# A change to a kernel

A Trainium2 kernel in raw Bass. Each change is traced through the code before it is run; then its result is given, and at the end why.

## The inputs

From the reference program:

~~~python
kernel_name = 'mk_adaln_d1_jaxref_r8_7e01bd'
~~~

The reference program's inputs, by name, type and shape:

~~~text
L0_attn_x: float32 [16, 256, 256]
L0_attn_w_qkv: float32 [768, 256]
L0_attn_b_qkv: float32 [768]
L0_attn_w_o: float32 [256, 256]
L0_attn_b_o: float32 [256]
L0_ffn_router_w: float32 [8, 256]
L0_ffn_gate_w: float32 [8, 512, 256]
L0_ffn_up_w: float32 [8, 512, 256]
L0_ffn_down_w: float32 [8, 256, 512]
L0_c: float32 [16, 256]
L0_wmod: float32 [256, 1536]
~~~

## The kernel

This version passes the check below. Parts that the changes do not touch are left out, as marked.

~~~python
from contextlib import ExitStack
import concourse.bass as bass
from concourse import mybir
F32 = mybir.dt.float32
F16 = mybir.dt.float16
ALU = mybir.AluOpType
ACT = mybir.ActivationFunctionType
AX = mybir.AxisListType
P = 128
B, S, D = 16, 256, 256
H, HD = 16, 16
E, I = 8, 512
KD = D // P
TT = S // P
NT = B * TT
PAIRS = H // 2
GROUPS = H // 4
EPS = 1e-5
TOP_P = 0.9
GATE_MIN = 0.25
XS = 16.0
WS = 256.0
QS = XS / HD ** 0.5
SS = XS * XS
MAXK = 256.0
VW = 32
STACK = 3 * HD
EARLY = 2
LATE = E - EARLY
TB = 512
NB = B * S // TB
BT = TB // P
IJ = I // P
CHUNKS = EARLY * IJ
CLEARED = 4
GU_SCALE = XS * WS
WPIECE = 2 * KD * P
STAGED = 2 * KD * I + IJ * D
class Batch:
    def __init__(self, half, par):
        self.half, self.par = half, par
        self.n = 2 * half + par
    def at(self, d):
        p = self.par + d
        return Batch(self.half + p // 2, p % 2)
    @property
    def real(self):
        return not isinstance(self.n, int) or 0 <= self.n < B
def wait(engine, sem, value):
    if isinstance(value, int) and value <= 0:
        return
    engine.wait_ge(sem, value)
def adaln_block(nc, x, wqkv_t, bqkv_p, wo_t, b_o, router_t, gate_t, up_t, down_t, c_t, wmod, out):
    with ExitStack() as ctx:
        def sb(name, shape, dt=F32):
            return ctx.enter_context(nc.sbuf_tensor(name, shape, dt))
        def sem(name):
            return ctx.enter_context(nc.semaphore(name))
        bank = ctx.enter_context(nc.psum_tensor("bank", [P, 8, 512], F32))
# ... lines 60 to 124 left out
        before = sb("before", [P, TT, E, E])
# ... lines 126 to 129 left out
        sg_e = sb("sg_e", [P, S])
# ... lines 131 to 161 left out
        q_d = nc.dram_tensor("q_scratch", [2, 2, D, S], F16, kind="Internal").ap()
        k_d = nc.dram_tensor("k_scratch", [2, 2, D, S], F16, kind="Internal").ap()
        x1_d = nc.dram_tensor("residual", [B, S, D], F32, kind="Internal").ap()
        gates_d = nc.dram_tensor("gates_scratch", [2, B, D], F32, kind="Internal").ap()
        names = """c_in wmod_in wqkv_in wo_in bias_in bo_in bias_s_ready ident_ready tanhc_ready siluc_ready mod_done
# ... lines 167 to 173 left out
            tied_ready joined_ready weighed_ready cum_ready w_ready
            gu_in dn_in wgu_h wgu_l wdn_h wdn_l gu_done th_ready sg_ready hf_ready hidh_ready hidl_ready
            y_done acc_ready gb_in fin_mul fin_add out_done
            gue_done the_ready sge_ready hfe_ready hideh_ready hidel_ready ye_done x1f_in last_in last_mul last_add""".split()
        s = {n: sem(n) for n in names}
        x_in = [sem(f"x_in{p}") for p in range(2)]
# ... lines 180 to 183 left out
        def passes(w_hi, w_lo, a_hi, a_lo):
            return ((w_hi, a_hi), (w_hi, a_lo), (w_lo, a_hi))
        def early_bank(c, i):
            return 5 if c.real or i % 2 == 0 else 0
        def down_bank(c, e):
            return 7 if c.real else (4, 5)[e]
        def run_stage_one(engine, iteration, between={}):
            for n in range(-3, 4):
                if n in between:
                    between[n]()
                iteration(Batch(n // 2, n % 2))
            with engine.Fori(2, (B - 2) // 2) as half:
                iteration(Batch(half, 0))
                iteration(Batch(half, 1))
            for n in range(B - 2, B + 2):
                if n in between:
                    between[n]()
                iteration(Batch(n // 2, n % 2))
        def run_stage_two(engine, step, drain):
            def middle(e):
                with engine.Fori(0, NB // 2 - 1) as m:
                    step(e, 2 * m + 1, 1, before=(e, 2 * m))
                    step(e, 2 * m + 2, 0, before=(e, 2 * m + 1))
# ... lines 207 to 216 left out
        def _(sp):
# ... lines 218 to 224 left out
            def load_expert(e):
                for g, w in enumerate((gate_t, up_t)):
                    sp.dma_start(staged_gu[:, g * KD:(g + 1) * KD, :],
                                 w[bass.ds(e, 1)].rearrange("a (k p) i -> p (a k) i", p=P)).then_inc(s["gu_in"], 16)
                sp.dma_start(staged_dn.rearrange("p (j d) -> p j d", j=IJ),
                             down_t[bass.ds(e, 1)].rearrange("a (j p) d -> p (a j) d", p=P)).then_inc(s["dn_in"], 16)
            def store_gates():
                wait(sp, s["gates_ready"], 2)
                sp.dma_start(gates_d.rearrange("g b d -> b g d"), gate_r[:, :, :]).then_inc(s["gates_out"], 16)
            def load_first():
                wait(sp, s["consts_ready"], 4)
                load_expert(0)
            def iteration(c):
# ... lines 238 to 274 left out
                if c.real:
                    if isinstance(c.n, int) and c.n == 0:
                        wait(sp, s["gates_out"], 16)
                    wait(sp, s["gated_ready"], c.n)
                    sp.dma_start(ga_bc[:, :], gates_d[0, bass.ds(c.n, 1), :].rearrange("a d -> (a d)").partition_broadcast(P)).then_inc(s["ga_in"], 16)
            def load_next(e):
                wait(sp, s["wgu_h"], IJ * e)
                wait(sp, s["wgu_l"], IJ * e)
                wait(sp, s["wdn_h"], e)
                wait(sp, s["wdn_l"], e)
                load_expert(e)
# ... lines 286 to 290 left out
            def finish(blk):
                sp.dma_start(gb_bc[:, :, :].rearrange("p b d -> p (b d)"),
                             gates_d[1, bass.ds(2 * blk, 2), :].rearrange("b d -> (b d)").partition_broadcast(P)).then_inc(s["gb_in"], 16)
                sp.dma_start(x1f, x1_d[bass.ds(2 * blk, 2)].rearrange("b (t p) d -> p (b t) d", p=P)).then_inc(s["x1f_in"], 16)
                wait(sp, s["fin_add"], blk + 1)
                sp.dma_start(out[bass.ds(2 * blk, 2)].rearrange("b (t p) d -> p (b t) d", p=P),
                             fin).then_inc(s["out_done"], 16)
# ... lines 298 to 309 left out
        def _(pool):
# ... lines 311 to 323 left out
            def clear_acc():
                pool.wait_ge(s["mod_done"], 2)
                pool.wait_ge(s["siluc_ready"], 1)
                pool.wait_ge(s["wsplit_h"], 3)
                pool.wait_ge(s["wsplit_l"], 3)
                for q in range(CLEARED):
                    pool.memset(acc[:, q * NT // CLEARED:(q + 1) * NT // CLEARED, :].rearrange("p t d -> p (t d)"), 0.0).then_inc(s["acc_ready"], 1)
            def inverse_deviation(mv, ve, rs, mv_sem, ve_sem, rs_sem, n):
                pool.wait_ge(s[mv_sem], TT * (n + 1))
                pool.tensor_tensor(ve[:, :], mv[:, :, 1], eps[:, :], ALU.add).then_inc(s[ve_sem], 1)
                pool.wait_ge(s[ve_sem], n + 1)
                pool.tensor_tensor(rs[:, :], ve[:, :], halfpow[:, :], ALU.pow).then_inc(s[rs_sem], 1)
            def hidden_low(a, i):
                if a.real:
                    wait(pool, s["hideh_ready"], CHUNKS * a.n + i + 1)
                    pool.tensor_tensor(hid_el[:, i // IJ, i % IJ, :], hf_e[:, i % 2, :], hid_eh[:, i // IJ, i % IJ, :],
                                       ALU.subtract).then_inc(s["hidel_ready"], 1)
# ... lines 341 to 354 left out
                hidden_low(a, 2)
                if o.real:
                    wait(pool, s["ah_ready"], o.n + 1)
                    pool.tensor_tensor(al[:, :, :], aT[:, :, :], ah[:, :, :], ALU.subtract).then_inc(s["al_ready"], 1)
                hidden_low(a, 3)
                hidden_low(a, 4)
                if o.real:
                    wait(pool, s["proj_ready"], o.n + 1)
                    wait(pool, s["ga_in"], 16 * (o.n + 1))
                    pool.tensor_tensor(proj[:, :, :], proj[:, :, :], ga_bc[:, :].unsqueeze(1).to_broadcast([P, TT, D]),
                                       ALU.mult).then_inc(s["gated_ready"], 1)
                    wait(pool, s["gated_ready"], o.n + 1)
                    wait(pool, xr_in[o.par], 16 * (o.half + 1))
                    tile = xr[:, o.par, :, :]
                    pool.tensor_tensor(tile, tile, proj[:, :, :], ALU.add).then_inc(s["x1_ready"], 1)
                hidden_low(a, 5)
                if o.real:
                    inverse_deviation(mv2, ve2, rs2, "mv2_ready", "ve2_ready", "rs2_ready", o.n)
                hidden_low(a, 6)
                if m.real:
                    inverse_deviation(mv1, ve1, rs1, "mv1_ready", "ve1_ready", "rs1_ready", m.n)
                hidden_low(a, 7)
            run_stage_one(pool, iteration, {0: clear_acc})
            def finish(blk):
                pool.wait_ge(s["acc_ready"], CLEARED + BT * (NB * (E - 1) + blk + 1))
                pool.wait_ge(s["gb_in"], 16 * (blk + 1))
                wait(pool, s["out_done"], 16 * blk)
                for b in range(2):
                    pool.tensor_tensor(fin[:, TT * b:TT * (b + 1), :], acc[:, bass.ds(BT * blk + TT * b, TT), :],
                                       gb_bc[:, b, :].unsqueeze(1).to_broadcast([P, TT, D]), ALU.mult).then_inc(s["fin_mul"], 1)
                pool.wait_ge(s["x1f_in"], 16 * (blk + 1))
                pool.wait_ge(s["fin_mul"], 2 * (blk + 1))
                pool.tensor_tensor(fin, fin, x1f, ALU.add).then_inc(s["fin_add"], 1)
            finish(0)
            with pool.Fori(1, NB - 1) as blk:
                finish(blk)
        @block.scalar
        def _(act):
            act.wait_ge(s["c_in"], 16)
            act.activation(tanh_c[:, :, :], c32, ACT.Tanh, scale=0.5).then_inc(s["tanhc_ready"], 1)
            act.wait_ge(s["wqkv_in"], 16)
            act.activation(wq_h[:, :, :], wq32, ACT.Copy, scale=WS).then_inc(s["wsplit_h"], 1)
            act.wait_ge(s["wo_in"], 32)
            act.activation(wo_h[:, :, :], wo32, ACT.Copy, scale=WS).then_inc(s["wsplit_h"], 1)
            act.activation(wr_h[:, :, :], wr32, ACT.Copy, scale=WS).then_inc(s["wsplit_h"], 1)
            def modulated(dst, src, norm, n, done):
                for k in range(KD):
                    act.activation(dst[:, k, :], src[:, k, :], ACT.Identity, scale=modv[:, 2 * norm + 1, k, bass.ds(n, 1)],
                                   bias=modv[:, 2 * norm, k, bass.ds(n, 1)]).then_inc(s[done], 1)
            def split_gu(place, j):
                act.activation(gu_h[:, place, j, :].rearrange("p (g m) -> p g m", g=2 * KD), staged_gu[:, :, j * P:(j + 1) * P],
                               ACT.Copy, scale=WS).then_inc(s["wgu_h"], 1)
            def split_dn(place, e):
                act.wait_ge(s["dn_in"], 16 * (e + 1))
                act.activation(dn_h[:, place, :, :].rearrange("p j d -> p (j d)"), staged_dn, ACT.Copy, scale=WS).then_inc(s["wdn_h"], 1)
            def first_late(c, j):
                if isinstance(c.n, int) and c.n == B + 1:
                    if j == 0:
                        act.wait_ge(s["gu_in"], 32 * (EARLY + 1))
                        act.wait_ge(s["gue_done"], CHUNKS * (B - 1) + IJ)
                    split_gu(0, j)
            def tanh_piece(c, a, i):
                if a.real:
                    wait(act, s["gue_done"], CHUNKS * a.n + i + 1)
                    wait(act, s["sge_ready"], CHUNKS * a.n + i)
                    act.activation(th_e[:, :], bank[:, early_bank(c, i), 0:S], ACT.Tanh, scale=0.5 / GU_SCALE).then_inc(s["the_ready"], 1)
            def hidden_high(a, i):
                if a.real:
                    wait(act, s["hfe_ready"], CHUNKS * a.n + i + 1)
                    wait(act, s["ye_done"], TT * EARLY * a.n)
                    act.activation(hid_eh[:, i // IJ, i % IJ, :], hf_e[:, i % 2, :], ACT.Copy).then_inc(s["hideh_ready"], 1)
            def iteration(c):
                n, o, a = c.at(1), c.at(-1), c.at(-2)
                misc = [bank[:, 6 + i, :].rearrange("p (k s) -> p k s", k=2) for i in range(2)]
                def exponentials(pair):
                    if c.real:
                        wait(act, s["scT_done"], PAIRS * c.n + pair + 1)
                        if pair % 2 == 0:
                            wait(act, s["pv_done"], GROUPS * c.n + pair // 2 - 1)
                        r = 2 * (pair % 2)
                        act.activation(prob[:, pair // 2 % 2, r:r + 2, :, :].rearrange("p a b c -> p (a b c)"),
                                       bank[:, r:r + 2, :].rearrange("p a b -> p (a b)"),
                                       ACT.Exp, scale=1.0 / SS).then_inc(s["exp_done"], 1)
                def sums(half):
                    if c.real:
                        wait(act, s["pv_done"], GROUPS * c.n + 2 * (half + 1))
                        wait(act, s["tn_done"], TT * c.n)
                        act.activation(au[:, 2 * half:2 * half + 2, :].rearrange("p g s -> p (g s)"), bank[:, 4, :],
                                       ACT.Copy).then_inc(s["au_ready"], 1)
                tanh_piece(c, a, 0)
                if n.real:
                    if isinstance(n.n, int) and n.n == 0:
                        act.wait_ge(s["modv_ready"], 2)
                        act.wait_ge(s["bias_s_ready"], 3)
                    wait(act, s["t1_done"], n.n + 1)
                    wait(act, s["hl_ready"], n.n)
                    modulated(hT, misc[0], 0, n.n, "hT_ready")
                    wait(act, s["hT_ready"], 2 * (n.n + 1))
                    wait(act, s["vp_done"], n.n)
                    act.activation(hh[:, :, :], hT[:, :, :], ACT.Copy).then_inc(s["hh_ready"], 1)
                hidden_high(a, 0)
                tanh_piece(c, a, 1)
                hidden_high(a, 1)
                if n.real:
                    wait(act, s["qp_done"], n.n + 1)
                    wait(act, s["ql_ready"], n.n)
                    for m in range(2):
                        act.activation(q32[:, m, :], misc[1][:, m, :], ACT.Identity, scale=QS / GU_SCALE,
                                       bias=bias_s[:, m:m + 1]).then_inc(s["q32_ready"], 1)
                    wait(act, s["q32_ready"], 2 * (n.n + 1))
                    wait(act, s["scr_written"], 64 * n.n)
                    act.activation(qh[:, :, :], q32[:, :, :], ACT.Copy).then_inc(s["qh_ready"], 1)
                tanh_piece(c, a, 2)
                if n.real:
                    wait(act, s["kp_done"], n.n + 1)
                    wait(act, s["kl_ready"], n.n)
                    for m in range(2):
                        act.activation(k32[:, m, :], misc[0][:, m, :], ACT.Identity, scale=XS / GU_SCALE,
                                       bias=bias_s[:, 2 + m:3 + m]).then_inc(s["k32_ready"], 1)
                    wait(act, s["k32_ready"], 2 * (n.n + 1))
                    act.activation(kh[:, :, :], k32[:, :, :], ACT.Copy).then_inc(s["kh_ready"], 1)
                hidden_high(a, 2)
                tanh_piece(c, a, 3)
                if o.real:
                    wait(act, s["ta_done"], o.n + 1)
                    wait(act, s["al_ready"], o.n)
                    for k in range(KD):
                        act.activation(aT[:, k, :], misc[1][:, k, :], ACT.Identity, scale=XS,
                                       bias=bias_s[:, 4 + k:5 + k]).then_inc(s["aT_ready"], 1)
                    wait(act, s["aT_ready"], 2 * (o.n + 1))
                    wait(act, s["op_done"], o.n)
                    act.activation(ah[:, :, :], aT[:, :, :], ACT.Copy).then_inc(s["ah_ready"], 1)
                if n.real:
                    wait(act, s["vp_done"], n.n + 1)
                    wait(act, s["pv_done"], GROUPS * (n.n - 1))
                    if isinstance(n.n, int) and n.n < 2:
                        act.wait_ge(s["consts_ready"], 4)
                    for t in range(TT):
                        act.activation(vx[:, n.par, t, :, 0:HD], misc[0][:, t, :].rearrange("p (h d) -> p h d", h=H),
                                       ACT.Copy, scale=1.0 / GU_SCALE).then_inc(s["v_ready"], 1)
                hidden_high(a, 3)
                first_late(c, 0)
                tanh_piece(c, a, 4)
                hidden_high(a, 4)
                first_late(c, 1)
                tanh_piece(c, a, 5)
                hidden_high(a, 5)
                first_late(c, 2)
                if isinstance(c.n, int) and c.n == 1:
                    split_early(1)
                exponentials(0)
                exponentials(1)
                tanh_piece(c, a, 6)
                exponentials(2)
                hidden_high(a, 6)
                first_late(c, 3)
                exponentials(3)
                tanh_piece(c, a, 7)
                exponentials(4)
                sums(0)
                hidden_high(a, 7)
                exponentials(5)
                if o.real:
                    wait(act, s["t2_done"], o.n + 1)
                    wait(act, s["h2l_ready"], o.n)
                    modulated(h2T, misc[1], 1, o.n, "h2T_ready")
                exponentials(6)
                if o.real:
                    wait(act, s["h2T_ready"], 2 * (o.n + 1))
                    act.activation(h2h[:, :, bass.ds(S * o.n, S)], h2T[:, :, :], ACT.Copy).then_inc(s["h2h_ready"], 1)
                exponentials(7)
                sums(1)
                if isinstance(c.n, int) and c.n == B + 1:
                    act.wait_ge(s["ye_done"], TT * (EARLY * (B - 1) + 1))
                    split_dn(0, EARLY)
                if o.real:
                    wait(act, s["lsh_ready"], o.n + 1)
                    wait(act, s["rp_ready"], o.n)
                    act.activation(pexp[:, :, :], lsh[:, :, :], ACT.Exp, scale=1.0 / GU_SCALE).then_inc(s["pexp_ready"], 1)
            def split_early(e):
                act.wait_ge(s["gu_in"], 32 * (e + 1))
                for j in range(IJ):
                    split_gu(e, j)
                split_dn(e, e)
            run_stage_one(act, iteration, {0: lambda: split_early(0)})
            def step(e, blk, par, before, refill_gu=False, refill_dn=False):
                done = IJ * (NB * e + blk)
                for j in range(IJ):
                    wait(act, s["gu_done"], done + j + 1)
                    wait(act, s["sg_ready"], done + j - 1)
                    act.activation(th[j % 2], bank[:, 2 * (j % 2), :], ACT.Tanh, scale=0.5 / GU_SCALE).then_inc(s["th_ready"], 1)
                    wait(act, s["hf_ready"], done + j + 1)
                    act.activation(hid_h[:, par, j, :], hf[j % 2], ACT.Copy).then_inc(s["hidh_ready"], 1)
                    if refill_gu:
                        if j == 0:
                            act.wait_ge(s["gu_in"], 32 * (EARLY + e + 2))
                        split_gu(0, j)
                if refill_dn:
                    wait(act, s["y_done"], BT * NB * e)
                    split_dn(0, EARLY + e)
            run_stage_two(act, step, lambda e, blk, par: None)
        @block.vector
        def _(dve):
            dve.wait_ge(s["tanhc_ready"], 1)
            dve.scalar_tensor_tensor(out=silu_c[:, :, :], in0=tanh_c[:, :, :], scalar=1.0, in1=c32,
                                     op0=ALU.add, op1=ALU.mult).then_inc(s["siluc_ready"], 1)
            dve.wait_ge(s["bias_in"], 16)
            for first, scale in ((0, QS), (2, XS), (4, XS)):
                dve.tensor_scalar(bias_s[:, first:first + 2], bias_p[:, first:first + 2], scale, None,
                                  ALU.mult).then_inc(s["bias_s_ready"], 1)
            def split_gu(place, count, j):
                dve.wait_ge(s["wgu_h"], count)
                dve.scalar_tensor_tensor(out=gu_l[:, place, j, :].rearrange("p (g m) -> p g m", g=2 * KD),
                                         in0=staged_gu[:, :, j * P:(j + 1) * P], scalar=WS,
                                         in1=gu_h[:, place, j, :].rearrange("p (g m) -> p g m", g=2 * KD),
                                         op0=ALU.mult, op1=ALU.subtract).then_inc(s["wgu_l"], 1)
            def split_dn(place, e):
                dve.wait_ge(s["wdn_h"], e + 1)
                dve.scalar_tensor_tensor(out=dn_l[:, place, :, :].rearrange("p j d -> p (j d)"), in0=staged_dn, scalar=WS,
                                         in1=dn_h[:, place, :, :].rearrange("p j d -> p (j d)"),
                                         op0=ALU.mult, op1=ALU.subtract).then_inc(s["wdn_l"], 1)
            def split_expert(place, e):
                for j in range(IJ):
                    split_gu(place, IJ * e + j + 1, j)
                split_dn(place, e)
            def modulation_and_weights():
                dve.wait_ge(s["mod_done"], 1)
                made = bank[:, 6, 0:4 * KD * B].rearrange("p (l w n) -> p l w n", l=2, w=2)
                kept = modv[:, :, :, :].rearrange("p (l w) k b -> p l w (k b)", w=2)
                dve.tensor_scalar(kept[:, :, 0, :], made[:, :, 0, :], XS / 2, None, ALU.mult).then_inc(s["modv_ready"], 1)
# ... lines 585 to 612 left out
                even, odd = stats[:, :, 1:3], stats[:, :, 4:6]
                total, apart, apart2 = parts[:, :, 0:2], parts[:, :, 2], parts[:, :, 3]
                dve.tensor_tensor(total, even, odd, ALU.add).then_inc(halves_sem, 1)
                dve.tensor_tensor(apart, even[:, :, 0], odd[:, :, 0], ALU.subtract).then_inc(halves_sem, 1)
                wait(dve, halves_sem, 2 * (n + 1))
                dve.scalar_tensor_tensor(out=apart2, in0=apart, scalar=0.25, in1=apart, op0=ALU.mult, op1=ALU.mult).then_inc(parts_sem, 1)
                dve.tensor_scalar(mv[:, :, 0], total[:, :, 0], 0.5, None, ALU.mult).then_inc(mv_sem, 1)
                wait(dve, parts_sem, n + 1)
                dve.scalar_tensor_tensor(out=mv[:, :, 1], in0=total[:, :, 1], scalar=1.0 / D, in1=apart2,
                                         op0=ALU.mult, op1=ALU.add).then_inc(mv_sem, 1)
            def normalise(xn, mv, rs, done, src):
                for t in range(TT):
                    dve.tensor_scalar(xn[:, t, :], src[:, t, :], mv[:, t, 0:1], rs[:, t:t + 1], ALU.subtract, ALU.mult).then_inc(s[done], 1)
            def route_logits(o):
                wait(dve, s["rt_done"], o.n + 1)
                logits = bank[:, 6, 0:TT * E].rearrange("p (t e) -> p t e", t=TT)
                dve.tensor_reduce(lmax[:, :], logits, AX.X, ALU.max).then_inc(s["lmax_ready"], 1)
                wait(dve, s["lmax_ready"], o.n + 1)
                dve.tensor_tensor(lsh[:, :, :], logits, lmax[:, :].unsqueeze(2).to_broadcast([P, TT, E]),
                                  ALU.subtract).then_inc(s["lsh_ready"], 1)
            mine = rp[:, :, :].unsqueeze(3).to_broadcast([P, TT, E, E])
            other = rp[:, :, :].unsqueeze(2).to_broadcast([P, TT, E, E])
            def route_sum(a):
                wait(dve, s["pexp_ready"], a.n + 1)
                dve.tensor_reduce(psum_r[:, :], pexp[:, :, :], AX.X, ALU.add).then_inc(s["rsum_ready"], 1)
                wait(dve, s["rsum_ready"], a.n + 1)
                dve.reciprocal(prec[:, :], psum_r[:, :]).then_inc(s["prec_ready"], 1)
            def route_probabilities(a):
                wait(dve, s["prec_ready"], a.n + 1)
                dve.tensor_tensor(rp[:, :, :], pexp[:, :, :], prec[:, :].unsqueeze(2).to_broadcast([P, TT, E]),
                                  ALU.mult).then_inc(s["rp_ready"], 1)
            def route_order(a):
                wait(dve, s["rp_ready"], a.n + 1)
                dve.tensor_tensor(ties[:, :, :, :], other, mine, ALU.is_equal).then_inc(s["ties_ready"], 1)
                dve.tensor_tensor(before[:, :, :, :], other, mine, ALU.is_gt).then_inc(s["before_ready"], 1)
                wait(dve, s["ties_ready"], a.n + 1)
                dve.tensor_tensor(ties[:, :, :, :], ties[:, :, :, :], earlier[:, :, :].unsqueeze(1).to_broadcast([P, TT, E, E]),
                                  ALU.mult).then_inc(s["tied_ready"], 1)
            def route_join(a):
                wait(dve, s["before_ready"], a.n + 1)
                wait(dve, s["tied_ready"], a.n + 1)
                dve.tensor_tensor(before[:, :, :, :], before[:, :, :, :], ties[:, :, :, :], ALU.add).then_inc(s["joined_ready"], 1)
            def route_weigh(a):
                wait(dve, s["joined_ready"], a.n + 1)
                dve.tensor_tensor(ties[:, :, :, :], before[:, :, :, :], other, ALU.mult).then_inc(s["weighed_ready"], 1)
            def route_cumulate(a):
                wait(dve, s["weighed_ready"], a.n + 1)
                dve.tensor_reduce(cum[:, :, :], ties[:, :, :, :], AX.X, ALU.add).then_inc(s["cum_ready"], 1)
            def route_weights(a):
                wait(dve, s["cum_ready"], a.n + 1)
                dve.scalar_tensor_tensor(out=wts[:, bass.ds(TT * a.n, TT), :], in0=cum[:, :, :], scalar=TOP_P, in1=rp[:, :, :],
                                         op0=ALU.is_le, op1=ALU.mult).then_inc(s["w_ready"], 1)
            def gated_piece(c, a, i):
                if a.real:
                    wait(dve, s["the_ready"], CHUNKS * a.n + i + 1)
                    dve.scalar_tensor_tensor(out=sg_e[:, :], in0=th_e[:, :], scalar=1.0, in1=bank[:, early_bank(c, i), 0:S],
                                             op0=ALU.add, op1=ALU.mult).then_inc(s["sge_ready"], 1)
                    wait(dve, s["sge_ready"], CHUNKS * a.n + i + 1)
                    wait(dve, s["hidel_ready"], CHUNKS * a.n + i - 1)
                    dve.scalar_tensor_tensor(out=hf_e[:, i % 2, :], in0=sg_e[:, :], scalar=0.5 / GU_SCALE ** 2,
                                             in1=bank[:, early_bank(c, i), S:2 * S], op0=ALU.mult, op1=ALU.mult).then_inc(s["hfe_ready"], 1)
            def early_share(c, a, e):
                if a.real:
                    wait(dve, s["w_ready"], a.n + 1)
                    wait(dve, s["ye_done"], TT * (EARLY * a.n + e + 1))
                    wait(dve, s["acc_ready"], CLEARED + TT * (EARLY * a.n + e))
                    for t in range(TT):
                        tile = acc[:, bass.ds(TT * a.n + t, 1), :].rearrange("p a d -> p (a d)")
                        dve.scalar_tensor_tensor(out=tile, in0=bank[:, down_bank(c, e), t * D:(t + 1) * D],
                                                 scalar=wts[:, bass.ds(TT * a.n + t, 1), e:e + 1].rearrange("p a b -> p (a b)"),
                                                 in1=tile, op0=ALU.mult, op1=ALU.add).then_inc(s["acc_ready"], 1)
            def iteration(c):
                n, o, a, m = c.at(1), c.at(-1), c.at(-2), c.at(2)
                def maxima(c, pair):
                    if not c.real:
                        return
                    wait(dve, s["sc_done"], PAIRS * c.n + pair + 1)
                    if pair == 0:
                        wait(dve, s["nmt_done"], c.n)
                    r = 2 * (pair % 2)
                    dve.tensor_reduce(mx[:, :, :, pair].rearrange("p t o -> p o t"),
                                      bank[:, r:r + 2, :].rearrange("p o (t s) -> p o t s", t=TT),
                                      AX.X, ALU.max).then_inc(s["max_done"], 1)
                def first_late(j):
                    if isinstance(c.n, int) and c.n == B + 1:
                        split_gu(0, IJ * EARLY + j + 1, j)
                def route(*steps):
                    if a.real:
                        for step in steps:
                            step(a)
                route(route_sum)
                gated_piece(c, a, 0)
                route(route_probabilities)
                maxima(c, 2)
                if o.real:
                    wait(dve, s["ta_done"], o.n)
                    for t in range(TT):
                        heads = bank[:, 7 - t, :].rearrange("p (h w) -> p h w", h=H)
                        wait(dve, s["tn_done"], TT * o.n + t + 1)
                        dve.reciprocal(rec[:, t, :], heads[:, :, HD]).then_inc(s["rec_ready"], 1)
                    for t in range(TT):
                        heads = bank[:, 7 - t, :].rearrange("p (h w) -> p h w", h=H)
                        wait(dve, s["rec_ready"], TT * o.n + t + 1)
                        dve.tensor_tensor(at[:, t, :].rearrange("p (h d) -> p h d", h=H), heads[:, :, 0:HD],
                                          rec[:, t, :].unsqueeze(2).to_broadcast([P, H, HD]), ALU.mult).then_inc(s["at_ready"], 1)
                gated_piece(c, a, 1)
                maxima(c, 3)
                maxima(c, 4)
                gated_piece(c, a, 2)
                maxima(c, 5)
                route(route_order)
# ... lines 724 to 726 left out
                gated_piece(c, a, 4)
                first_late(0)
                route(route_join)
                if c.real:
# ... lines 731 to 740 left out
                gated_piece(c, a, 5)
                first_late(1)
                route(route_cumulate)
                if m.real:
# ... lines 745 to 747 left out
                if c.real:
                    early_share(c, a, 0)
                if isinstance(c.n, int) and c.n == 1:
                    split_expert(1, 1)
                if o.real:
                    wait(dve, s["x1_ready"], o.n + 1)
                    statistics(bn2, parts2, mv2, 2, xr[:, o.par, :, :], o.n)
                gated_piece(c, a, 6)
                first_late(2)
                if not c.real:
                    gated_piece(c, a, 7)
                    first_late(3)
                if o.real:
                    wait(dve, s["rs2_ready"], o.n + 1)
# ... lines 762 to 770 left out
                if o.real:
                    wait(dve, s["h2h_ready"], o.n + 1)
                    dve.tensor_tensor(h2l[:, :, bass.ds(S * o.n, S)], h2T[:, :, :], h2h[:, :, bass.ds(S * o.n, S)],
                                      ALU.subtract).then_inc(s["h2l_ready"], 1)
                if isinstance(c.n, int) and c.n == -1:
                    gates()
                    split_expert(0, 0)
                maxima(n, 0)
                if isinstance(c.n, int) and c.n == B + 1:
                    split_dn(0, EARLY)
                early_share(c, a, 1)
                if o.real:
# ... lines 783 to 785 left out
            def add_share(e, blk, t):
                done = BT * (NB * e + blk) + t
                wait(dve, s["y_done"], done + 1)
                tile = acc[:, bass.ds(BT * blk + t, 1), :].rearrange("p a d -> p (a d)")
                dve.scalar_tensor_tensor(out=tile, in0=bank[:, 4 + t, 0:D],
                                         scalar=wts[:, bass.ds(BT * blk + t, 1), bass.ds(EARLY + e, 1)].rearrange("p a b -> p (a b)"),
                                         in1=tile, op0=ALU.mult, op1=ALU.add).then_inc(s["acc_ready"], 1)
            def step(e, blk, par, before, refill_gu=False, refill_dn=False):
                done = IJ * (NB * e + blk)
                for j in range(IJ):
# ... lines 796 to 805 left out
                    if refill_gu:
                        split_gu(0, IJ * (EARLY + e + 1) + j + 1, j)
                if refill_dn:
                    split_dn(0, EARLY + e)
            def drain(e, blk, par):
                dve.wait_ge(s["last_in"], 32)
                for t in range(BT):
                    add_share(e, blk, t)
                    tile = acc[:, BT * blk + t, :]
                    wait(dve, s["acc_ready"], CLEARED + NT * (E - 1) + BT * blk + t + 1)
                    dve.tensor_tensor(tile, tile, gbl[:, t // TT, :], ALU.mult).then_inc(s["last_mul"], 1)
                    wait(dve, s["last_mul"], t + 1)
                    dve.tensor_tensor(tile, tile, x1l[:, t, :], ALU.add).then_inc(s["last_add"], 1)
            run_stage_two(dve, step, drain)
        @block.tensor
        def _(pe):
# ... lines 822 to 837 left out
            def product(dst, weights, moving, pieces, count=None):
                terms = [pair for k in range(pieces) for pair in passes(*weights(k), *moving(k))]
                for i, (w, a) in enumerate(terms):
                    mm = pe.matmul(dst, w, a, start=(i == 0), stop=(i == len(terms) - 1))
                return mm
            def iteration(c):
                n, o, a = c.at(1), c.at(-1), c.at(-2)
                def gate_up_piece(i):
                    if a.real:
                        e, j = i // IJ, i % IJ
                        wait(pe, s["wgu_l"], i + 1)
                        if i == 0:
                            wait(pe, s["h2h_ready"], a.n + 1)
                            wait(pe, s["h2l_ready"], a.n + 1)
                        spare = early_bank(c, i) != 5
                        wait(pe, s["hfe_ready"], CHUNKS * a.n + i - (0 if c.real or i == 0 else 1))
                        if spare:
                            wait(pe, s["exp_done"], PAIRS * B)
                        elif i == 0 and not o.real:
                            wait(pe, s["acc_ready"], CLEARED + TT * EARLY * a.n)
                        tokens = bass.ds(S * a.n, S)
                        for g in range(2):
                            mm = product(bank[:, early_bank(c, i), g * S:(g + 1) * S],
                                         lambda k: (gu_h[:, e, j, (g * KD + k) * P:(g * KD + k + 1) * P],
                                                    gu_l[:, e, j, (g * KD + k) * P:(g * KD + k + 1) * P]),
                                         lambda k: (h2h[:, k, tokens], h2l[:, k, tokens]), KD)
                        mm.then_inc(s["gue_done"], 1)
                def early_down(e, t):
                    if a.real:
                        if t == 0:
                            wait(pe, s["wdn_l"], e + 1)
                            wait(pe, s["hidel_ready"], CHUNKS * a.n + IJ * (e + 1))
                            if not c.real:
                                wait(pe, s["au_ready"], 2 * B)
                            elif e > 0 and o.real:
                                wait(pe, s["h2T_ready"], 2 * (o.n + 1))
                            else:
                                wait(pe, s["nm_ready"], c.n + 1)
                            wait(pe, s["acc_ready"], CLEARED + TT * (EARLY * a.n + (e if c.real else 0)))
                        mm = product(bank[:, down_bank(c, e), t * D:(t + 1) * D],
                                     lambda j: (hid_eh[:, e, j, t * P:(t + 1) * P], hid_el[:, e, j, t * P:(t + 1) * P]),
                                     lambda j: (dn_h[:, e, j, :], dn_l[:, e, j, :]), IJ)
                        mm.then_inc(s["ye_done"], 1)
                def scores(c, pair):
                    if not c.real:
                        return
                    if pair == 0:
                        wait(pe, stack_in[c.par], 12 * 16 * (c.half + 1))
# ... lines 886 to 895 left out
                    mm.then_inc(s["sc_done"], 1)
                def scores_transposed(pair):
                    if not c.real:
                        return
                    if pair == 0:
                        wait(pe, nm_in[c.par], 32 * (c.half + 1))
                    if pair < 2:
                        wait(pe, s["max_done"], PAIRS * c.n + PAIRS - 1 + pair)
                    else:
                        wait(pe, s["exp_done"], PAIRS * c.n + pair - 1)
                    for t in range(TT):
                        for odd in range(2):
                            rows = slice(64 * odd, 64 * odd + STACK + 1)
                            mm = pe.matmul(bank[:, 2 * (pair % 2) + odd, t * S:(t + 1) * S],
                                           kst[rows, c.par, pair, t * P:(t + 1) * P], qst[rows, c.par, pair, :],
                                           start=True, stop=True)
                    mm.then_inc(s["scT_done"], 1)
                def weighted_values(group):
                    if not c.real:
                        return
                    wait(pe, s["exp_done"], PAIRS * c.n + 2 * (group + 1))
                    if group == 0:
                        wait(pe, s["v_ready"], TT * (c.n + 1))
                    if group % 2 == 0:
                        wait(pe, s["au_ready"], 2 * c.n + group // 2)
                    for t in range(TT):
                        for i in range(4):
                            mm = pe.matmul(bank[VW * i:VW * (i + 1), 4, (group % 2) * S:(group % 2 + 1) * S],
                                           vx[:, c.par, t, 4 * group + i, :], prob[:, group % 2, i, t, :],
                                           start=(t == 0), stop=(t == TT - 1), skip_group_check=True,
                                           tile_position=(0, VW * i))
                    mm.then_inc(s["pv_done"], 1)
                def transpose_tiles(which, src, done):
                    for k in range(KD):
                        for t in range(TT):
                            mm = pe.transpose(bank[:, which, k * S + t * P:k * S + (t + 1) * P], src[:, t, k * P:(k + 1) * P], ident[:, :])
                    mm.then_inc(s[done], 1)
                def ln1_transposed():
                    if n.real:
                        if isinstance(c.n, int) and c.n < 2:
                            wait(pe, s["v_ready"], TT * n.n)
                        wait(pe, s["lsh_ready"], c.n - 1)
                        wait(pe, s["xn1_ready"], TT * (n.n + 1))
                        transpose_tiles(6, xn1, "t1_done")
# ... lines 940 to 953 left out
                def q_or_k(which):
                    if n.real:
                        done, piece = (("qp_done", 0), ("kp_done", 2))[which]
                        wait(pe, s["hh_ready"], n.n + 1)
                        wait(pe, s["hl_ready"], n.n + 1)
                        if isinstance(n.n, int) and n.n == 0:
                            wait(pe, s["wsplit_l"], 3)
                            wait(pe, s["gr_ready"], 1)
# ... lines 962 to 973 left out
                def attention_transposed():
                    if o.real:
                        wait(pe, s["at_ready"], TT * (o.n + 1))
                        if n.real:
                            wait(pe, s["q32_ready"], 2 * (n.n + 1))
                        transpose_tiles(7, at, "ta_done")
                def v():
                    if n.real:
                        wait(pe, s["k32_ready"], 2 * (n.n + 1))
                        for t in range(TT):
                            mm = product(bank[:, 6, t * D:(t + 1) * D],
                                         lambda k: (hh[:, k, t * P:(t + 1) * P], hl[:, k, t * P:(t + 1) * P]),
                                         lambda k: (wq_h[:, k, 2 * D:3 * D], wq_l[:, k, 2 * D:3 * D]), KD)
                        mm.then_inc(s["vp_done"], 1)
                def maxima_transposed():
                    if c.real:
                        wait(pe, s["max_done"], PAIRS * (c.n + 1))
                        if o.real:
                            wait(pe, s["aT_ready"], 2 * (o.n + 1))
                        elif n.real:
                            wait(pe, s["q32_ready"], 2 * (n.n + 1))
                        for t in range(TT):
                            mm = pe.transpose(bank[0:H, 7, t * P:(t + 1) * P],
                                              mx[:, t, :, :].rearrange("p o s -> p (o s)"), ident[:, :])
                        mm.then_inc(s["nmt_done"], 1)
                def output_projection():
                    if o.real:
                        wait(pe, s["ah_ready"], o.n + 1)
                        wait(pe, s["al_ready"], o.n + 1)
                        if n.real:
                            wait(pe, s["v_ready"], TT * (n.n + 1))
                        for t in range(TT):
                            mm = product(bank[:, 6, t * D:(t + 1) * D],
                                         lambda k: (ah[:, k, t * P:(t + 1) * P], al[:, k, t * P:(t + 1) * P]),
                                         lambda k: (wo_h[:, k, :], wo_l[:, k, :]), KD)
                        mm.then_inc(s["op_done"], 1)
                def ln2_transposed():
                    if o.real:
                        wait(pe, s["xn2_ready"], TT * (o.n + 1))
                        if c.real:
                            wait(pe, s["nm_ready"], c.n + 1)
                        if c.real and a.real:
                            wait(pe, s["acc_ready"], CLEARED + TT * (EARLY * a.n + 1))
                        transpose_tiles(7, xn2, "t2_done")
                def router():
                    if o.real:
                        wait(pe, s["h2h_ready"], o.n + 1)
                        wait(pe, s["h2l_ready"], o.n + 1)
                        for t in range(TT):
                            tokens = bass.ds(S * o.n + t * P, P)
                            mm = product(bank[:, 6, t * E:(t + 1) * E],
                                         lambda k: (h2h[:, k, tokens], h2l[:, k, tokens]),
                                         lambda k: (wr_h[:, k, :], wr_l[:, k, :]), KD)
                        mm.then_inc(s["rt_done"], 1)
                gate_up_piece(0)
                ln1_transposed()
                scores(c, 2)
                attention_by_token(0)
                scores(c, 3)
                attention_by_token(1)
                gate_up_piece(1)
                scores(c, 4)
                q_or_k(0)
                gate_up_piece(2)
                scores(c, 5)
                q_or_k(1)
                attention_transposed()
                gate_up_piece(3)
                scores(c, 6)
                v()
                scores(c, 7)
                gate_up_piece(4)
                output_projection()
                maxima_transposed()
                gate_up_piece(5)
                if not c.real and a.real:
                    gate_up_piece(6)
                    gate_up_piece(7)
                    early_down(0, 0)
                    early_down(0, 1)
                    ln2_transposed()
                    early_down(1, 0)
                    early_down(1, 1)
                    router()
                    return
                early_down(0, 0)
                early_down(0, 1)
                scores_transposed(0)
                scores_transposed(1)
                gate_up_piece(6)
                scores_transposed(2)
                weighted_values(0)
                scores_transposed(3)
                gate_up_piece(7)
                scores_transposed(4)
                weighted_values(1)
                scores_transposed(5)
                ln2_transposed()
                scores_transposed(6)
                weighted_values(2)
                scores_transposed(7)
                early_down(1, 0)
                scores(n, 0)
                early_down(1, 1)
                router()
                weighted_values(3)
                scores(n, 1)
            run_stage_one(pe, iteration)
            def gate_up(e, blk, j, first):
                done = IJ * (NB * e + blk)
                if first:
                    wait(pe, s["wgu_l"], IJ * (EARLY + e) + j + 1)
                wait(pe, s["hf_ready"], done + j - 1)
                tokens = bass.ds(TB * blk, TB)
                for g in range(2):
                    mm = product(bank[:, 2 * (j % 2) + g, :],
                                 lambda k: (gu_h[:, 0, j, (g * KD + k) * P:(g * KD + k + 1) * P],
                                            gu_l[:, 0, j, (g * KD + k) * P:(g * KD + k + 1) * P]),
                                 lambda k: (h2h[:, k, tokens], h2l[:, k, tokens]), KD)
                mm.then_inc(s["gu_done"], 1)
            def down(e, blk, par, t):
                done = BT * (NB * e + blk)
                if t == 0:
                    wait(pe, s["wdn_l"], EARLY + e + 1)
                    wait(pe, s["hidl_ready"], IJ * (NB * e + blk + 1))
                wait(pe, s["acc_ready"], CLEARED + NT * EARLY + done + t + 1 - BT)
                mm = product(bank[:, 4 + t, 0:D],
                             lambda j: (hid_h[:, par, j, t * P:(t + 1) * P], hid_l[:, par, j, t * P:(t + 1) * P]),
                             lambda j: (dn_h[:, 0, j, :], dn_l[:, 0, j, :]), IJ)
                mm.then_inc(s["y_done"], 1)
            def step(e, blk, par, before, refill_gu=False, refill_dn=False):
                for j in range(IJ):
                    gate_up(e, blk, j, first=(before is None or refill_dn))
                    if before is not None:
                        down(*before, 1 - par, j)
                if before is None:
                    pe.wait_ge(s["lsh_ready"], B)
                    pe.wait_ge(s["acc_ready"], CLEARED + NT * EARLY)
            def drain(e, blk, par):
                for t in range(BT):
                    down(e, blk, par, t)
            pe.wait_ge(s["hfe_ready"], CHUNKS * B)
            run_stage_two(pe, step, drain)
def kernel(**inputs):
    import numpy as np
    import concourse.bacc as bacc
    from concourse.bass_utils import run_bass_kernel_spmd
    t = lambda name: np.asarray(inputs[name])
    arrays = {
        "x": t("L0_attn_x"),
        "wqkv_t": t("L0_attn_w_qkv").T,
        "bqkv_p": t("L0_attn_b_qkv").reshape(6, P).T,
# ... lines 1126 to 1136 left out
    args = [nc.dram_tensor(k, v.shape, mybir.dt.from_np(v.dtype), kind="ExternalInput").ap() for k, v in arrays.items()]
    out = nc.dram_tensor("out", (B, S, D), F32, kind="ExternalOutput").ap()
    adaln_block(nc, *args, out)
    r = run_bass_kernel_spmd(nc, [arrays], core_ids=[0])
    return r.results[0]["out"]
~~~

## The check

Each version is built for the chip and then run in the instruction-level simulator with its race detector on. The run must end, and the outputs must be finite and agree with the reference within bounds. A version can fail by a data race, a semaphore race, a deadlock, NaN or inf, wrong values, a read of memory that it has not written, or a refusal by the build. The simulator fills memory that was never written with NaN and refuses most reads of bytes that still belong to an earlier tile. The race detector takes semaphore waits and drains, with what follows from them, as order. Queue order serves between TensorE's matmuls and transposes, except in the row-tile case below; on another engine it does not order a compute instruction's write after an earlier compute instruction's read, whatever the distance. It also counts as data races, when nothing orders them, two engines on one PSUM bank and 32-partition quadrant, reads included; two matmuls from different row tiles of one tiling mode into one bank and quadrant; and two Pool instructions in which different Q7 cores both read or both write the same 16 partitions, the cores being counted from each operand's start partition. A wait on an engine's compute instruction covers its earlier compute instructions. Most reads of SBUF or PSUM bytes last written under another tensor's name are refused, padding included.

## Change 1, to the kernel above

~~~diff
--- before.py
+++ after.py
@@ -407,12 +407,11 @@
             def split_dn(place, e):
                 act.wait_ge(s["dn_in"], 16 * (e + 1))
                 act.activation(dn_h[:, place, :, :].rearrange("p j d -> p (j d)"), staged_dn, ACT.Copy, scale=WS).then_inc(s["wdn_h"], 1)
-            def first_late(c, j):
-                if isinstance(c.n, int) and c.n == B + 1:
-                    if j == 0:
-                        act.wait_ge(s["gu_in"], 32 * (EARLY + 1))
-                        act.wait_ge(s["gue_done"], CHUNKS * (B - 1) + IJ)
-                    split_gu(0, j)
+            def first_late(j):
+                if j == 0:
+                    act.wait_ge(s["gu_in"], 32 * (EARLY + 1))
+                    act.wait_ge(s["gue_done"], CHUNKS * (B - 1) + IJ)
+                split_gu(0, j)
             def tanh_piece(c, a, i):
                 if a.real:
                     wait(act, s["gue_done"], CHUNKS * a.n + i + 1)
@@ -441,6 +440,17 @@
                         wait(act, s["tn_done"], TT * c.n)
                         act.activation(au[:, 2 * half:2 * half + 2, :].rearrange("p g s -> p (g s)"), bank[:, 4, :],
                                        ACT.Copy).then_inc(s["au_ready"], 1)
+                if isinstance(c.n, int) and c.n == B + 1:
+                    tanh_piece(c, a, 0)
+                    for i in range(1, CHUNKS):
+                        tanh_piece(c, a, i)
+                        hidden_high(a, i - 1)
+                        if i > IJ - 1:
+                            first_late(i - IJ)
+                    hidden_high(a, CHUNKS - 1)
+                    act.wait_ge(s["ye_done"], TT * (EARLY * (B - 1) + 1))
+                    split_dn(0, EARLY)
+                    return
                 tanh_piece(c, a, 0)
                 if n.real:
                     if isinstance(n.n, int) and n.n == 0:
@@ -493,13 +503,10 @@
                         act.activation(vx[:, n.par, t, :, 0:HD], misc[0][:, t, :].rearrange("p (h d) -> p h d", h=H),
                                        ACT.Copy, scale=1.0 / GU_SCALE).then_inc(s["v_ready"], 1)
                 hidden_high(a, 3)
-                first_late(c, 0)
                 tanh_piece(c, a, 4)
                 hidden_high(a, 4)
-                first_late(c, 1)
                 tanh_piece(c, a, 5)
                 hidden_high(a, 5)
-                first_late(c, 2)
                 if isinstance(c.n, int) and c.n == 1:
                     split_early(1)
                 exponentials(0)
@@ -507,13 +514,12 @@
                 tanh_piece(c, a, 6)
                 exponentials(2)
                 hidden_high(a, 6)
-                first_late(c, 3)
                 exponentials(3)
+                exponentials(4)
                 tanh_piece(c, a, 7)
-                exponentials(4)
+                exponentials(5)
                 sums(0)
                 hidden_high(a, 7)
-                exponentials(5)
                 if o.real:
                     wait(act, s["t2_done"], o.n + 1)
                     wait(act, s["h2l_ready"], o.n)
@@ -524,9 +530,6 @@
                     act.activation(h2h[:, :, bass.ds(S * o.n, S)], h2T[:, :, :], ACT.Copy).then_inc(s["h2h_ready"], 1)
                 exponentials(7)
                 sums(1)
-                if isinstance(c.n, int) and c.n == B + 1:
-                    act.wait_ge(s["ye_done"], TT * (EARLY * (B - 1) + 1))
-                    split_dn(0, EARLY)
                 if o.real:
                     wait(act, s["lsh_ready"], o.n + 1)
                     wait(act, s["rp_ready"], o.n)
@@ -665,6 +668,7 @@
             def gated_piece(c, a, i):
                 if a.real:
                     wait(dve, s["the_ready"], CHUNKS * a.n + i + 1)
+                    wait(dve, s["hfe_ready"], CHUNKS * a.n + i)
                     dve.scalar_tensor_tensor(out=sg_e[:, :], in0=th_e[:, :], scalar=1.0, in1=bank[:, early_bank(c, i), 0:S],
                                              op0=ALU.add, op1=ALU.mult).then_inc(s["sge_ready"], 1)
                     wait(dve, s["sge_ready"], CHUNKS * a.n + i + 1)
@@ -1064,10 +1068,10 @@
                 scores_transposed(2)
                 weighted_values(0)
                 scores_transposed(3)
+                scores_transposed(4)
                 gate_up_piece(7)
-                scores_transposed(4)
+                scores_transposed(5)
                 weighted_values(1)
-                scores_transposed(5)
                 ln2_transposed()
                 scores_transposed(6)
                 weighted_values(2)
~~~

### Trace

1. Hunks in order.
 - ACT `first_late` loses its `c` test. It touches `staged_gu`, `gu_h[:, 0, j]`, `wgu_h`.
 - ACT `iteration` gets a separate path with `return` for c.n == 17. It touches `th_e`, `hid_eh`, `gu_h`, `dn_h`, PSUM banks 0 and 5, and the_ready, hideh_ready, wgu_h, wdn_h.
 - Three hunks remove the `first_late(c, 0..3)` calls. `exponentials(4)` moves ahead of `tanh_piece(7)`, and `exponentials(5)` ahead of `sums(0)`. Buffers: `prob`, banks 0-5.
 - The tail split_dn block is removed from the common path.
 - DVE `gated_piece` gains a wait on hfe_ready.
 - PE moves `scores_transposed(4)` before `gate_up_piece(7)` and `scores_transposed(5)` before `weighted_values(1)`.

2. The early return: what does it skip at c.n = 17? c = Batch(8,1); n = 18 and o = 16 are not real; a = 15 is real. Every skipped block is under `n.real`, `o.real`, `c.real` or `c.n == 1`, so none would have issued anything. The tail wait `ye_done >= 2*(2*15+1) = 62` and `split_dn(0, 2)` are repeated inside the new path. All four old `first_late(c, ·)` calls are gone, and the new ones use j = i-4 = 0..3. wgu_h still receives 4 increments and wdn_h one.

3. ACT order at 17 is now t0, t1, h0, t2, h1, t3, h2, t4, h3, f0, t5, h4, f1, t6, h5, f2, t7, h6, f3, h7, split_dn. Formerly h(i-1) came before t(i). Because h(i-1) waits for `hfe_ready >= 120+i`, that order also made `the_ready` for piece i imply that hf of piece i-1 was finished. DVE writes `sg_e` for piece i, and the hf instruction of piece i-1 reads `sg_e`. Does anything still order them? For c not real, PE waits only for `120 + i - 1`, so gue_done covers pieces up to i-2 and t(i) requires only `sge_ready >= 120+i`. The new DVE line `wait(dve, s["hfe_ready"], CHUNKS * a.n + i)` supplies exactly this: at i = 1 it waits for 121, the increment of piece 0's hf; at i = 7, for 127. At i = 0 it waits for 120, the previous batch's last piece. The read is complete before `sg_e` is rewritten.

4. Can that added wait hang? The increment it needs comes from an earlier DVE instruction, already issued at any i. For the first real a, n = 0 and i = 0, the value is 0 and the helper returns. Only DVE's hf instruction increments hfe_ready, so no other increment can satisfy it.

5. Is there a bank conflict from the new overlap at 17? t(i) may now run while DVE reads bank `early_bank(i-1)` for hf of i-1. Even pieces use 5 and odd pieces use 0, so t(i) and hf(i-1) are always on different banks. t0 is on bank 5; piece 7 of c = 16 was on bank 0, and PE's piece 0 waits for hfe_ready 120 anyway. PE writing piece i+1 into bank(i-1) waits for `hfe_ready >= 120 + i`, which covers hf(i-1), and hf(i-1) follows sg(i-1) and t(i-1). `th_e` is rewritten by t(i) only after sg(i-1), by the sge_ready wait.

6. `hf_e` slots at 17: gated(i) writes slot i%2 after `hidel_ready >= 120+i-1`, covering the low part of pieces up to i-2. That low part waited for hideh, so both ACT and Pool have read the slot. For i = 2 this needs h0; ACT issues h0 before t2. For i = 7 it needs h5; ACT issues h5 before t7. No cycle.

7. Does `first_late` race or deadlock at its later place? f0 comes after t4 and h3. It waits for gu_in 96 and gue_done 124, the end of pieces 0..3, which read place 0. PE reaches piece 3 on hfe_ready 122. DVE runs gated(4), then its `first_late(0)` waiting for wgu_h 9. f0 needs h3, which needs hfe_ready 124 (gated 3), and DVE has issued that earlier; the call for gated 3 is in left-out lines 724-726, where piece 3 must fall between 2 and 4 since the_ready and hfe_ready count in order. Then t5 needs sge 125, gated 4, also earlier. DVE f1 needs ACT f1, after h4 (hfe 125). DVE f2 follows gated(6); ACT f2 needs h5 (hfe 126). DVE gated(7) needs t7, which follows ACT f2. DVE f3 follows gated(7); ACT f3 needs h6 (hfe 127). Every dependency points backward. PE pieces 4..7 use place 1, with counts below 9 on wgu_l, long met.

8. Last part of 17: h7 needs hfe 128, issued by DVE's gated(7) before its `first_late(3)`. Then ye_done 62 needs `early_down(0, 0..1)`, whose wait is hidel 124, reached by Pool after h3. PE's bank-4 wait on acc_ready is for batch 14's shares, unchanged. DVE `split_dn(0, EARLY)` waits for wdn_h 3 before `early_share(c, a, 1)`. ACT's split_dn does not wait for that share. `dn_h[:, 0]` is rewritten after both tokens of expert 0 have been multiplied. The load of expert 2 is in left-out lines, but its printed `load_next` waits are met by the two early experts.

9. Middle trip c = 5 with the PE and ACT reorder. PE: scT3, scT4, gate7, scT5, wv1, ln2, scT6. ACT: e3, e4, t7, e5, sums(0), h7, modulated, e6.
 - scT4 waits for exp_done 40+3 = 43, i.e. e2 has read banks 0-1. e4 waits for scT_done 45 and pv_done 21, i.e. wv0 has read `prob[:, 0]`.
 - gate7 waits for hfe_ready 8*3+7 = 31 (piece 6). DVE's gated 6 needs t6 and earlier Pool work; none of it needs scT5 or wv1.
 - t7 waits for gue_done 32, from gate7, which precedes scT5 on PE. No cycle.
 - scT5 waits for exp_done 44, e3, already before t7 on ACT. It writes banks 2-3, which e3 has read.
 - e5 waits for scT_done 46. It writes `prob[:, 0, 2:4]`, whose reader wv0 was covered by e4's wait, passed earlier on this queue.
 - wv1 waits for exp_done 44 and reads `prob[:, 1]`; e6 overwrites that only after pv_done 22. sums(0) waits for the same 22 before reading bank 4. wv2 waits for au_ready 11.
 - scT6 waits for exp_done 45, e4, issued before t7. scT7 waits for 46, e5.

10. Row tiles: odd = 0 uses rows from 0 into banks 0 or 2; odd = 1 uses rows from 64 into banks 1 or 3. The swap never puts different row tiles in one bank. gate7 writes bank 5 with full rows, and wv1 writes bank 4 in column tiles. The zero-region rule for first matmuls in the Trainium skill's PSUM page clears a bank's quadrants: wv1's start clears bank-4 bits, but wv0's accumulation is already closed, as before.

11. ln2 and h7: ln2 waits on xn2_ready, nm_ready and acc_ready of expert 0's share. DVE lines 762-770, holding piece 7 for real c and xn2, are left out. Whichever comes first, gated 7 needs only t7 (after gate7, before ln2 on PE) and hidel 30 (Pool's hidden_low(5)). rs2 needs statistics, issued before gated 6. h7 behind e5 waits for scT5, which depends on nothing from h7. `early_down(1, 0)`, which needs hidel 32, is after scT7, and e5, e6 do not wait for it.

12. Ends of the range. At c = 0 and 1, a is not real, so t7 and gate7 vanish; scT4 at c = 0 waits for exp_done 3, scT5 for 4. At c = 15 the counts are those of step 9 shifted. At c = 16 ACT keeps h(i-1) before t(i) and PE takes its unchanged branch, with exp_done 128 needed for bank 0; ACT has issued all 128 at c = 15.

13. Weighing: the riskiest new access is DVE's rewrite of `sg_e` at c.n = 17, with t(i) ahead of h(i-1). It is closed by `wait(dve, s["hfe_ready"], CHUNKS * a.n + i)`. The score reorder retains matching waits on both queues, and no operand, shape or value changes. The remaining doubt is in left-out DVE lines. A pass is forecast.

Verdict before the run: it passes the check (chance of passing: 92 in 100).

### Result

The version passed the check.

## Why change 1 passed

A near version failed with a data race:

~~~text
RaceCondition: Single-core race (core 0)
WRITE(sg_e) without proper synchronization with prior op READ(sg_e) which is DVE instruction #1040, but this WRITE is only synchronized with DVE instructions through #1039.
Prior Instruction I-3755 : DVE TensorScalarPtr wait:S[hidel_ready]>=119 out=[dt.float32@hf_e_set:[[512, 128], [1, 256]]] in=[dt.float32@sg_e_set:[[256, 128], [1, 256]], 0.000000029802322387695313, dt.float32@bank_set+2816:[[4096, 128], [1, 256]]] op0=AluOpType.mult reverse0=False op1=AluOpType.mult reverse1=False apply_transpose=False is_tensor_scalar_addr=False is_scalar_tensor_tensor=True is_tensor_tensor_scan=False negate_second_output=False  update:S[hfe_ready]++1
[cut]
~~~

From that version to this one:

~~~diff
--- before.py
+++ after.py
@@ -669,4 +669,5 @@
                 if a.real:
                     wait(dve, s["the_ready"], CHUNKS * a.n + i + 1)
+                    wait(dve, s["hfe_ready"], CHUNKS * a.n + i)
                     dve.scalar_tensor_tensor(out=sg_e[:, :], in0=th_e[:, :], scalar=1.0, in1=bank[:, early_bank(c, i), 0:S],
                                              op0=ALU.add, op1=ALU.mult).then_inc(s["sge_ready"], 1)
~~~

The easiest break was `sg_e` at c.n = 17. The new ACT branch issues `tanh_piece(c, a, i)` before `hidden_high(a, i - 1)`. Before the change, the hfe_ready wait in `hidden_high` came first, so `the_ready` for piece i implied that piece i-1's hf instruction had finished reading `sg_e`. With the new order, `tanh_piece` implies only the previous `sge_ready`. PE's wait does not help either, because for non-real c it lags by one (`CHUNKS * a.n + i - 1`).

The added line `wait(dve, s["hfe_ready"], CHUNKS * a.n + i)` restores the order.

The near version lacks only that line. Its prior read waits for `S[hidel_ready]>=119` and reads `bank_set+2816`. That is 8*15 + 0 - 1 and bank 5 plus 256, so it is piece 0 of batch 15, at c.n = 17. The unordered write is therefore likely piece 1's sg instruction, which here waits for hfe_ready 121. The message's "only synchronized with DVE instructions through #1039" fits the write of piece 0's `sg_e`.

The rule comes from the check: outside TensorE, queue order does not order a compute instruction's write after an earlier compute instruction's read.

The moved score products keep their exp_done waits and the moved exponentials keep their scT_done and pv_done waits, and every producer they wait for still stands early enough on its queue that no wait closes a cycle.

On a chip. No chip run of this version is shown, and a pass in the simulator leaves that open.

The trace in hindsight. The forecast was right. Step 3 decided it: it asked what still orders the rewrite of `sg_e` after hf of piece i-1, found that PE's wait is one piece short, and closed the question with the added DVE wait at 121 for i = 1. The near version's message confirms this. One statement of step 1 is false, without effect on the verdict: two hunks, not three, remove the `first_late(c, 0..3)` calls, and the third ACT hunk there removes the tail split_dn block. Steps 7 and 11 partly rested on left-out DVE lines (the place of piece 3, and of piece 7 with xn2), and step 8 on the left-out load of expert 2. The pass settles those doubts for the simulator. It also settles the deadlock questions over `first_late` and over `gate_up_piece(7)` between the score products.

To carry over. When a software pipeline on one engine issues a stage ahead of the instruction whose wait used to come first, list the single-buffered tensors on the consuming engine. Check that each rewrite there still waits for the last read of the previous piece, even when both stand on the same queue.
